# A change to a kernel

A Trainium2 kernel in Tile for eight cores. Each change is traced through the code before it is run; then its result is given, and at the end why.

## The inputs

From the reference program:

~~~python
kernel_name = 'mk_adj_resnorm_d2_adj_r2_68d674'
_drawn_inputs = setup_float32
def setup_float32(seed: int=0):
    np.random.seed(seed)
    _w = jnp.asarray
    def _rec_inputs():
        import jax
        import jax.numpy as jnp
        _gk = jax.random.key(0)
        x = -0.000929 + 1 * jax.random.normal(jax.random.fold_in(_gk, 1), (8192, 64), jnp.float32)
        _a = jax.random.bernoulli(jax.random.fold_in(_gk, 2), 0.000488281, (8192, 8192))
        _a = jnp.logical_or(_a, jnp.swapaxes(_a, -1, -2))
        _a = jnp.logical_or(_a, jnp.eye(8192, dtype=bool))
        _af = _a.astype(jnp.float32)
        adj = _af
        return (x, adj)
    x, adj = _rec_inputs()
    def _L0_gnn_setup():
        import jax, jax.numpy as jnp
        import numpy as np
        N = 8192
        D_IN = 64
        D_OUT = 64
        EDGE_P = 0.002
        key = jax.random.key(0)
        kx, ka, kw = jax.random.split(key, 3)
        X = jax.random.normal(kx, (N, D_IN), dtype=jnp.float32)
        adj = (jax.random.uniform(ka, (N, N)) < EDGE_P).astype(jnp.float32)
        W = jax.random.normal(kw, (D_OUT, 2 * D_IN), dtype=jnp.float32) * (1.0 / np.sqrt(2 * D_IN))
        return {'X': X, 'adj': adj, 'W': W}
    _L0_gnn_all = _L0_gnn_setup()
    _L0_gnn_in = {k: v for k, v in _L0_gnn_all.items() if k in ('W',)}
    del _L0_gnn_all
    def _L1_gnn_setup():
        import jax, jax.numpy as jnp
        import numpy as np
        N = 8192
        IN_C = 64
        OUT_C = 64
        key = jax.random.key(0)
        k1, k2, k3 = jax.random.split(key, 3)
        x = jax.random.normal(k1, (N, IN_C), dtype=jnp.float32)
        adj = jax.random.uniform(k2, (N, N), dtype=jnp.float32)
        scale = jnp.sqrt(6.0 / (IN_C + OUT_C))
        weight = jax.random.uniform(k3, (IN_C, OUT_C), dtype=jnp.float32, minval=-scale, maxval=scale)
        return {'x': x, 'adj': adj, 'weight': weight}
    _L1_gnn_all = _L1_gnn_setup()
    _L1_gnn_in = {k: v for k, v in _L1_gnn_all.items() if k in ('weight',)}
    del _L1_gnn_all
    return {'x': x, 'adj': adj, 'L0_gnn_W': _L0_gnn_in['W'], 'L1_gnn_weight': _L1_gnn_in['weight']}
def setup_float32(seed=0):
    import zlib
    import numpy as np
    out = dict(_drawn_inputs(seed))
    spreads = {}
    factors = {}
    for name, (base, spread) in spreads.items():
        noise = np.random.default_rng([zlib.crc32(name.encode()), seed]).standard_normal(out[name].shape)
        drawn = base * np.exp(spread * noise) if base else spread * noise
        out[name] = jnp.asarray(drawn.astype(out[name].dtype))
    for name, factor in factors.items():
        out[name] = (out[name] * factor).astype(out[name].dtype)
    return out
def setup_inputs():
    return {k: jnp.asarray(v).astype(jnp.bfloat16) for k, v in setup_float32(0).items()}
~~~

## The kernel

This version passes the check below.

~~~python
from contextlib import ExitStack
from concourse import bass, mybir
from concourse.masks import make_identity
BF = mybir.dt.bfloat16
F32 = mybir.dt.float32
ALU = mybir.AluOpType
ACTF = mybir.ActivationFunctionType
ET = mybir.EngineType
N, D, R = 8192, 64, 8
NT = 8
NCH = 64
EPS = 1e-5
GROUPS = [list(range(8))]
def input_shard_spec():
    return {}
def kernel(tc, ins, outs):
    nc = tc.nc
    x, adj, W, Wg = ins["x"], ins["adj"], ins["L0_gnn_W"], ins["L1_gnn_weight"]
    out = outs[0]
    pid = nc.gpsimd.partition_id()
    with ExitStack() as st:
        big = st.enter_context(tc.sbuf_pool(name="big", bufs=1))
        shr = st.enter_context(tc.sbuf_pool(name="shr", bufs=1))
        work = st.enter_context(tc.sbuf_pool(name="work", bufs=2))
        stage = st.enter_context(tc.sbuf_pool(name="stage", bufs=5))
        pT = st.enter_context(tc.psum_pool(name="pT", bufs=2))
        pL = st.enter_context(tc.psum_pool(name="pL", bufs=2))
        pM = st.enter_context(tc.psum_pool(name="pM", bufs=2))
        pA = st.enter_context(tc.psum_pool(name="pA", bufs=1))
        xs = shr.tile([128, R, NT * D], BF, name="xs", tag="s0")
        sT = shr.tile([128, R, 4, 128], BF, name="sT", tag="s1")
        wsb = big.tile([D, 2 * D], BF, name="wsb")
        wg = big.tile([D, D], BF, name="wg")
        at = [big.tile([128, 32, 128, 2], BF, name=f"at{t}") for t in range(NT)]
        ident = big.tile([128, 128], BF, name="ident")
        identf = big.tile([128, 128], F32, name="identf")
        ye = big.tile([128, NCH, 66], BF, name="ye")
        wt = big.tile([128, 2, 2 * D], BF, name="wt")
        wcc = big.tile([D, D], BF, name="wcc")
        xm = big.tile([128, NT, D], BF, name="xm")
        sx = big.tile([128, 4, 128], BF, name="sx")
        xw1 = big.tile([128, NT, D], F32, name="xw1")
        x1 = big.tile([128, NT, D], F32, name="x1")
        zm = [big.tile([128, 1, D], BF, name=f"zm{t}") for t in range(NT)]
        ym = big.tile([128, NT, D], BF, name="ym")
        epst = big.tile([128, 1], F32, name="epst")
        with tc.manual_schedule(engines={ET.PE, ET.SP, ET.DVE, ET.Activation}):
            xv = x[:, :].rearrange("(g r kp t) f -> g kp r (t f)", g=4, r=R, t=NT)
            nc.scalar.dma_start(out=wsb[:], in_=W[:, :])
            nc.scalar.dma_start(out=wg[:], in_=Wg[:, :])
            for g in range(4):
                nc.sync.dma_start(out=xs[32 * g:32 * g + 32, :, :], in_=xv[g])
                if g == 1:
                    pid_sp = nc.sync.partition_id()
            nc.vector.memset(epst[:], EPS)
            warm = work.tile([128, 1], F32, name="warm")
            nc.scalar.activation(warm[:], epst[:], ACTF.Sqrt)
            pieces = {}
            def rows_of(t, ib):
                rows = adj[bass.ds(pid_sp * 256 + 2048 * ib, 256), :]
                return rows.rearrange("(kp t) (g c) -> t g kp c", t=NT, g=4)[t]
            def load(t, halves=1):
                for h in range(halves):
                    w = 2048 // halves
                    for ib in range(4):
                        s = stage.tile([128, w], BF, name="stg")
                        nc.sync.dma_start(out=s[:], in_=rows_of(t, ib)[:, :, h * w:(h + 1) * w])
                        pieces[t, h, ib] = (s, w)
            def flip(t, ib, h=0):
                s, w = pieces[t, h, ib]
                nr = w // 256
                iv = s[:].bitcast(F32).rearrange("p (r k b) -> p r b k", r=nr, b=4)
                of = at[t][:, h * nr * 4:(h + 1) * nr * 4, :, :].rearrange("p a i two -> p a (i two)").bitcast(F32)
                ov = of[:, :, ib * 32:(ib + 1) * 32].rearrange("p (r b) i -> p r b i", b=4)
                nc.vector.transpose(ov, iv)
            for t in range(NT):
                load(t, 2 if t == NT - 1 else 1)
            make_identity(nc, ident[:])
            nc.gpsimd.tensor_copy(identf[:], ident[:])
            nc.gpsimd.memset(ye[:, :, 64:66], 1.0)
            cen = work.tile([D, D], F32, name="cen")
            nc.vector.tensor_scalar(cen[:], ident[0:D, 0:D], 1.0 / D, None, op0=ALU.subtract)
            pw3 = pM.tile([128, 2 * D], BF, name="pm")
            for h in range(2):
                for w in range(2):
                    nc.tensor.transpose(pw3[h * D:(h + 1) * D, w * D:(w + 1) * D], wsb[:, w * D:(w + 1) * D], ident[0:D, 0:D])
            nc.vector.memset(wt[:], 0.0)
            for h in range(2):
                for w in range(2):
                    nc.vector.tensor_copy(wt[h * D:(h + 1) * D, w, h * D:(h + 1) * D], pw3[h * D:(h + 1) * D, w * D:(w + 1) * D])
            def xtr(r2):
                pt = pT.tile([128, 8, 128], BF, name="pt")
                for k in range(8):
                    nc.tensor.transpose(pt[:, k, :], xs[:, r2 * 2 + k // 4, (k % 4) * 128:(k % 4 + 1) * 128], ident[:])
                eng = nc.vector.tensor_copy if r2 == 1 else nc.scalar.copy
                eng(sT[:, r2 * 2:r2 * 2 + 2, :, :].rearrange("p r q k -> p (r q) k"), pt[:])
            def ymm(r2):
                for r in range(2 * r2, 2 * r2 + 2):
                    py = pM.tile([128, 8, D], F32, name="pm")
                    for k in range(4):
                        nc.tensor.matmul(py[:, 2 * k:2 * k + 2, :], lhsT=sT[:, r, k, :], rhs=wt[:, 1, :], start=True, stop=True)
                    nc.scalar.copy(ye[:, r * 8:r * 8 + 8, 0:D], py[:])
            wf = work.tile([D, D], F32, name="wf")
            nc.scalar.copy(wf[:], wg[:])
            pw = pM.tile([128, 128], F32, name="pm")
            nc.tensor.matmul(pw[0:D, 0:D], lhsT=wf[:], rhs=cen[:], start=True, stop=True)
            wtc = work.tile([D, D], F32, name="wtc")
            nc.scalar.copy(wtc[:], pw[0:D, 0:D])
            xtr(0)
            pw2 = pM.tile([128, 128], F32, name="pm")
            nc.tensor.matmul(pw2[0:D, 0:D], lhsT=wtc[:], rhs=cen[:], start=True, stop=True)
            nc.scalar.copy(wcc[:], pw2[0:D, 0:D])
            xtr(1)
            ymm(0)
            xtr(2)
            ymm(1)
            xtr(3)
            ymm(2)
            ymm(3)
            nc.gpsimd.tensor_copy(sx[:].rearrange("p q k -> p (q k)"),
                                  sT[:].rearrange("p r q k -> p r (q k)")[:, bass.ds(pid, 1), :].rearrange("p a k -> p (a k)"))
            nc.gpsimd.tensor_copy(xm[:].rearrange("p t f -> p (t f)"),
                                  xs[:, bass.ds(pid, 1), :].rearrange("p a k -> p (a k)"))
            def xw1_mm():
                py = pM.tile([128, 8, D], F32, name="pm")
                for k in range(4):
                    nc.tensor.matmul(py[:, 2 * k:2 * k + 2, :], lhsT=sx[:, k, :], rhs=wt[:, 0, :], start=True, stop=True)
                nc.scalar.copy(xw1[:], py[:])
            zall = shr.tile([128, R, NT, D], BF, name="zall", tag="s0")
            yall = shr.tile([128, R, NT, D], BF, name="yall", tag="s1")
            def lhs(t, r, tau):
                return at[t][:, r * 4 + tau // 2, :, tau % 2]
            pas, us = {}, {}
            def l1(t, rs):
                if t not in pas:
                    pas[t] = pL.tile([128, 66], F32, name="pa")
                for r in rs:
                    for tau in range(NT):
                        nc.tensor.matmul(pas[t][:, 0:65], lhsT=lhs(t, r, tau), rhs=ye[:, r * 8 + tau, 0:65],
                                         start=(r == 0 and tau == 0), stop=(r == R - 1 and tau == NT - 1))
            def postA(t, fast=False):
                pa = pas[t]
                deg = work.tile([128, 1], F32, name="deg")
                nc.vector.tensor_scalar(deg[:], pa[:, 64:65], 1.0, None, op0=ALU.max)
                nc.vector.reciprocal(deg[:], deg[:])
                h = work.tile([128, D], F32, name="h")
                nc.vector.scalar_tensor_tensor(h[:], pa[:, 0:D], deg[:], xw1[:, t, :], op0=ALU.mult, op1=ALU.add)
                ub = work.tile([128, D], BF, name="ub")
                nc.vector.scalar_tensor_tensor(ub[:], h[:], 0.0, xm[:, t, :], op0=ALU.max, op1=ALU.add)
                u = work.tile([128, D], F32, name="u")
                rstd = work.tile([128, 1], F32, name="rstd")
                eng = nc.vector if fast else nc.gpsimd
                nc.vector.scalar_tensor_tensor(u[:], h[:], 0.0, xm[:, t, :], op0=ALU.max, op1=ALU.add)
                mv = work.tile([128, 2], F32, name="mv")
                if fast:
                    st6 = work.tile([128, 6], F32, name="st6")
                    nc.vector.bn_stats(st6[:], u[:])
                    nc.vector.bn_aggr(mv[:], st6[:])
                us[t] = (ub, u, mv, rstd)
            def post_tr(t, fast=False):
                ub, u, mv, rstd = us[t]
                pt = pM.tile([128, 128], BF, name="pm")
                nc.tensor.transpose(pt[0:D, :], ub[:], ident[:])
                uT = work.tile([D, 128], BF, name="uT")
                if fast:
                    nc.scalar.activation(rstd[:], mv[:, 1:2], ACTF.Sqrt, bias=epst[:], scale=1.0)
                    nc.vector.tensor_copy(uT[:], pt[0:D, :])
                else:
                    nc.scalar.copy(uT[:], pt[0:D, :])
                    junk = work.tile([128, D], F32, name="junk")
                    nc.scalar.activation(junk[:], u[:], ACTF.Identity, scale=-1.0 / D, accum_out=mv[:, 0:1])
                    junk = work.tile([128, D], F32, name="junk")
                    nc.scalar.activation(junk[:], u[:], ACTF.Square, bias=mv[:, 0:1], accum_out=mv[:, 1:2])
                    nc.scalar.activation(rstd[:], mv[:, 1:2], ACTF.Sqrt, bias=epst[:], scale=1.0 / D)
                us[t] += (uT,)
            def post_mm(t):
                ub, u, mv, rstd, uT = us[t]
                pz = pM.tile([128, D], F32, name="pm")
                nc.tensor.matmul(pz[:], lhsT=uT[:], rhs=wcc[:], start=True, stop=True)
                us[t] += (pz,)
            def postB(t, fast=False):
                ub, u, mv, rstd, uT, pz = us[t]
                nc.vector.reciprocal(rstd[:], rstd[:])
                if fast:
                    nc.vector.tensor_scalar(zm[t][:, 0, :], pz[:], rstd[:], None, op0=ALU.mult)
                else:
                    nc.scalar.activation(zm[t][:, 0, :], pz[:], ACTF.Copy, scale=rstd[:])
            def post_x1(t, fast=False):
                ub, u, mv, rstd, uT, pz = us[t]
                nc.gpsimd.tensor_scalar(x1[:, t, :], u[:], mv[:, 0:1], rstd[:],
                                        op0=ALU.subtract if fast else ALU.add, op1=ALU.mult)
            acc = [pA.tile([128, 4, D], F32, name=f"acc{g}") for g in range(2)]
            started = [False, False]
            left = {(t, tau) for t in range(NT) for tau in range(NT)}
            def l2(units):
                for t, tau in units:
                    left.remove((t, tau))
                    g = t // 4
                    done = not any(q[0] // 4 == g for q in left)
                    for r in range(R):
                        nc.tensor.matmul(acc[g][:, t % 4, :], lhsT=lhs(t, r, tau), rhs=zall[:, r, tau, :],
                                         start=not started[g], stop=done and r == R - 1, skip_group_check=True)
                        started[g] = True
            def l2_x1(t):
                g = t // 4
                nc.tensor.matmul(acc[g][:, t % 4, :], lhsT=identf[:], rhs=x1[:, t, :], start=not started[g], stop=False,
                                 skip_group_check=True)
                started[g] = True
            def avail(tmax, taumax):
                return sorted((q for q in left if q[0] <= tmax and q[1] <= taumax), key=lambda q: (q[1], q[0]))
            with tc.collective(replica_groups=GROUPS, shared_outs=[zall[:], yall[:]], sems=NT + 2) as cc:
                def send(dst, src, k):
                    inc = cc.remote_dma_broadcast_einops(dst, src, remote_sem=cc.sems[k], repeat="R p t f -> S p R t f")
                    cc.wait_inc(cc.sems[k], inc, acquire=[dst])
                def send_z(t):
                    send(zall[:, :, t:t + 1, :], zm[t][:], t)
                L = NT - 1
                for t in range(NT):
                    p = t - 1
                    if t == 0:
                        for ib in range(4):
                            flip(0, ib)
                        l1(0, range(R))
                        xw1_mm()
                        continue
                    safe = avail(p, p - 2)
                    l2(safe[:4])
                    if t < L:
                        flip(t, 0)
                        flip(t, 1)
                        if t < 5:
                            flip(t, 2)
                    else:
                        for ib in range(4):
                            flip(t, ib, 0)
                    postA(p)
                    post_tr(p)
                    l2(safe[4:6])
                    post_mm(p)
                    if t < L:
                        flip(t, 3 if t < 5 else 2)
                        postB(p)
                        if t >= 5:
                            flip(t, 3)
                        send_z(p)
                        post_x1(p)
                        l2(avail(p, p - 1))
                        l1(t, range(R))
                        l2_x1(p)
                    else:
                        l1(t, range(4))
                        flip(t, 0, 1)
                        flip(t, 1, 1)
                        postB(p)
                        send_z(p)
                        post_x1(p)
                        flip(t, 2, 1)
                        flip(t, 3, 1)
                        l2(avail(p, p - 1))
                        l2_x1(p)
                        l1(t, range(4, 8))
                postA(L, True)
                fill = avail(L, L - 1)
                l2(fill[:4])
                post_tr(L, True)
                l2(fill[4:5])
                post_mm(L)
                postB(L, True)
                send_z(L)
                post_x1(L, True)
                l2(fill[5:])
                l2_x1(L)
                t = L
                for g in range(2):
                    l2(avail(4 * g + 3, t))
                    sq = work.tile([128, 4, D], F32, name="sq")
                    ss = work.tile([128, 4], F32, name="ss")
                    for q in range(4):
                        nc.scalar.activation(sq[:, q, :], acc[g][:, q, :], ACTF.Square, accum_out=ss[:, q:q + 1])
                    rs = work.tile([128, 4], F32, name="rs")
                    nc.scalar.activation(rs[:], ss[:], ACTF.Sqrt, bias=epst[:], scale=1.0 / D)
                    nc.vector.reciprocal(rs[:], rs[:])
                    nc.vector.tensor_tensor(ym[:, 4 * g:4 * g + 4, :], acc[g][:], rs[:].unsqueeze(2).to_broadcast([128, 4, D]), op=ALU.mult)
                    send(yall[:, :, 4 * g:4 * g + 4, :], ym[:, 4 * g:4 * g + 4, :], NT + g)
            ov = out[:, :].rearrange("(g r kp t) f -> g kp r (t f)", g=4, r=R, t=NT)
            for h in range(2):
                for g in range(4):
                    (nc.sync if g % 2 == 0 else nc.scalar).dma_start(
                        out=ov[g][:, :, h * 256:(h + 1) * 256],
                        in_=yall[32 * g:32 * g + 32, :, 4 * h:4 * h + 4, :].rearrange("p r t f -> p r (t f)"))
~~~

## The check

Each version is built for the chip and then run in the instruction-level simulator with its race detector on. The run must end, and the outputs must be finite and agree with the reference within bounds. A version can fail by a data race, a semaphore race, a deadlock, NaN or inf, wrong values, a read of memory that it has not written, or a refusal by the build. The simulator fills memory that was never written with NaN and refuses most reads of bytes that still belong to an earlier tile. Tile gives a tile its slot at its first write; tiles of one tag take their slots in the order in which the code first writes them, while other ready work may be reordered; a deadlock over slots is found when the kernel is built. The race detector takes semaphore waits and drains, with what follows from them, as order. Queue order serves between TensorE's matmuls and transposes, except in the row-tile case below; on another engine it does not order a compute instruction's write after an earlier compute instruction's read, whatever the distance. It also counts as data races, when nothing orders them, two engines on one PSUM bank and 32-partition quadrant, reads included; two matmuls from different row tiles of one tiling mode into one bank and quadrant; and two Pool instructions in which different Q7 cores both read or both write the same 16 partitions, the cores being counted from each operand's start partition. A wait on an engine's compute instruction covers its earlier compute instructions. Most reads of SBUF or PSUM bytes last written under another tensor's name are refused, padding included.

## Change 1, to the kernel above

~~~diff
--- before.py
+++ after.py
@@ -1,6 +1,8 @@
 from contextlib import ExitStack
 from concourse import bass, mybir
+from concourse.libnrt import PhysicalAddress
 from concourse.masks import make_identity
+from concourse.replica_groups import get_dma_mask_from_physical, logical_to_physical_core_id
 BF = mybir.dt.bfloat16
 F32 = mybir.dt.float32
 ALU = mybir.AluOpType
@@ -127,7 +129,7 @@
                     nc.tensor.matmul(py[:, 2 * k:2 * k + 2, :], lhsT=sx[:, k, :], rhs=wt[:, 0, :], start=True, stop=True)
                 nc.scalar.copy(xw1[:], py[:])
             zall = shr.tile([128, R, NT, D], BF, name="zall", tag="s0")
-            yall = shr.tile([128, R, NT, D], BF, name="yall", tag="s1")
+            yall = shr.tile([128, 2, R, 4 * D], BF, name="yall", tag="s1")
             def lhs(t, r, tau):
                 return at[t][:, r * 4 + tau // 2, :, tau % 2]
             pas, us = {}, {}
@@ -281,10 +283,24 @@
                     nc.scalar.activation(rs[:], ss[:], ACTF.Sqrt, bias=epst[:], scale=1.0 / D)
                     nc.vector.reciprocal(rs[:], rs[:])
                     nc.vector.tensor_tensor(ym[:, 4 * g:4 * g + 4, :], acc[g][:], rs[:].unsqueeze(2).to_broadcast([128, 4, D]), op=ALU.mult)
-                    send(yall[:, :, 4 * g:4 * g + 4, :], ym[:, 4 * g:4 * g + 4, :], NT + g)
+                for arm in tc.SwitchCoreId([ET.Pool], n=256):
+                    rank = arm.logical % 8
+                    root = logical_to_physical_core_id(arm.logical - rank, arm.node_id_4, trn_type="TRN2")
+                    pa = PhysicalAddress.from_phys(root)
+                    mask = get_dma_mask_from_physical(int(arm) % 128, root)
+                    for g in range(2):
+                        cc.remote_dma(yall[:, g, rank, :], ym[:, 4 * g:4 * g + 4, :].rearrange("p t f -> p (t f)"),
+                                      remote_sem=cc.sems[NT + g], pid=pa.pnc, routing_id=pa.rid, dma_engine_mask=mask)
+                    if rank == 0:
+                        inc = 0
+                        for q in range(8):
+                            ps = logical_to_physical_core_id(arm.logical + q, arm.node_id_4, trn_type="TRN2")
+                            inc += bin(get_dma_mask_from_physical(ps, root)).count("1")
+                        for g in range(2):
+                            cc.wait_inc(cc.sems[NT + g], inc, acquire=[yall[:, g]])
             ov = out[:, :].rearrange("(g r kp t) f -> g kp r (t f)", g=4, r=R, t=NT)
             for h in range(2):
                 for g in range(4):
                     (nc.sync if g % 2 == 0 else nc.scalar).dma_start(
                         out=ov[g][:, :, h * 256:(h + 1) * 256],
-                        in_=yall[32 * g:32 * g + 32, :, 4 * h:4 * h + 4, :].rearrange("p r t f -> p r (t f)"))
+                        in_=yall[32 * g:32 * g + 32, h, :, :])
~~~

### Trace

1. The diff, hunk by hunk.
 - Imports: `PhysicalAddress`, `get_dma_mask_from_physical`, `logical_to_physical_core_id`.
 - `yall` goes from `[128, R, NT, D]` to `[128, 2, R, 4 * D]`, still tag `s1` of pool `shr`, one slot.
 - The `send(yall...)` inside the `g` loop goes, with its `wait_inc` on `cc.sems[NT + g]`.
 - After the loop, `tc.SwitchCoreId([ET.Pool], n=256)` gives each core an arm. The arm sends two `remote_dma` copies to `root`, and only the `rank == 0` arm waits on semaphores 8 and 9.
 - The store reads `yall[32 * g:32 * g + 32, h, :, :]`.

2. Space and shape of `yall`. The old size is 8 * 8 * 64 * 2 = 8192 bytes per partition. The new size is 2 * 8 * 256 * 2 = 8192 bytes. `sT`, its predecessor under `s1`, has 8 * 4 * 128 * 2 = 8192 bytes. The slot size is unchanged, and the two tensors cover exactly the same bytes.

3. Does the new layout give the store the right elements? For `h`, the output wants columns `h * 256:(h + 1) * 256` of `(t f)`, which are t = 4h..4h+3. For half g, the sender writes `ym[:, 4 * g:4 * g + 4, :]` flattened as `p (t f)` into `yall[:, g, rank, :]`, 256 elements.
 - h=0, r=0: `yall[.., 0, 0, :]` holds t=0..3 of rank 0.
 - h=0, r=4: rank 4, t=0..3.
 - h=1, r=7: rank 7, t=4..7.
 The store's input is `[32, 8, 256]` and its target `ov[g][:, :, ...]` is `[32, 8, 256]`. On a core whose `yall` is full, the mapping is right.

4. The operands of `remote_dma`. Source and destination are SBUF, bf16, 128 partitions in dim 0, with one contiguous run of 512 bytes per partition. The source is `ym`, written by the two `nc.vector.tensor_tensor` instructions. Both precede the switch in the code, so Tile has a tracked write to order the send after. No PSUM and no cast is involved. The destinations of different ranks are disjoint in dim 2, and the halves are disjoint in dim 1, so no two senders meet in one byte.

5. The count at the root. Could semaphore 8 or 9 be waited on with a wrong total? `inc` sums the popcount of `get_dma_mask_from_physical(ps, root)` for q=0..7. Each sender uses `get_dma_mask_from_physical(int(arm) % 128, root)` as its engine mask. If `int(arm) % 128` is the physical core of that arm, the q-th term is the q-th sender's engine count. For rank 0, `arm.logical + q` runs over the group's eight cores. The Trainium skill says a DMA's engines finish independently and the semaphore counts them, so a total over all senders is the form required. The printed lines do not show how `remote_dma` counts internally; nothing in them contradicts the sum. Semaphores 8 and 9 each have one use only, so no later stream can fill the count.

6. Could a sender write into the root while the root still reads `sT` through the same slot? The last readers of `sT` are `ymm(3)` and the Pool copy into `sx`, both before the collective. `shared_outs=[zall[:], yall[:]]` hands both tensors to the collective as a whole, so readiness is announced for `yall` as for `zall`. In addition, every core's final values need `zall` rows from core 0's own layer-1 blocks, which come after its `ymm` matmuls and, through `xw1`, after the `sx` copy. No early overwrite is found.

7. The removed waits. Before the change, `send` was executed by every core: a broadcast into all eight copies of `yall`, then `cc.wait_inc(cc.sems[k], inc, acquire=[dst])` on every core. Thus each core's own `yall` had been written and acquired before the store. After the change, who writes `yall` on core 3?
 - Core 0's two copies go to `root`, core 0.
 - Core 3's copies go to `pid=pa.pnc`, computed from `arm.logical - rank`, again core 0.
 - Core 7's copies also go to core 0.
 No copy names core 3 as its destination, and no local instruction writes `yall`. The same holds for cores 1 to 7.

8. Who still reads `yall` on core 3? The store loop `for h in range(2): for g in range(4):` stands outside the switch and has no rank test. Each core therefore issues eight DMAs, from `yall[0:32, 0]` to `yall[96:128, 1]`, over all 8192 bytes of each partition. Is there a line that skips these on a non-root core? The only rank test is `if rank == 0:` in the arm, and it encloses only the `inc` sum and `wait_inc`. None skips the store.

9. What lies in those bytes on core 3? Tag `s1` has one slot, and `sT` filled it through `eng(sT[:, r2 * 2:r2 * 2 + 2, ...], pt[:])` for r2=0..3: all eight r, all 128 partitions, 8192 bytes. Nothing writes them later on that core. The store reads them under the name `yall`, while their last writer was `sT`. The check refuses most reads of bytes last written under another tensor's name. On core 0 all 16 blocks (2 halves times 8 ranks) arrive and are acquired, so core 0 alone is clean.

10. Could this show as wrong values instead? If the stale read were allowed, cores 1 to 7 would store transposed x as their `out`, which matters only if their outputs are compared. The refusal comes at the read itself, before any comparison. It needs no particular timing, since on seven of the eight cores the bytes are never written under the name `yall`.

11. Weighing. Layout, space, operands and the semaphore sum hold on the printed lines; the mask helpers' behaviour stays unseen. The unguarded store on cores 1 to 7 reads a tile that no one writes there, in a slot still holding `sT`, on every schedule. The forecast is a refused read of another tile's bytes, ahead of any value mismatch. The remaining uncertainty is whether such a read on non-root cores is checked when only the root's result is meant to count.

Verdict before the run: it reads memory that it has not written, or goes out of bounds (chance of passing: 22 in 100).

### Result

The version read memory that it had not written, or went out of bounds.

~~~text
concourse.bass_interp.WorkerFailure: Worker process crashed during simulation: 2 (exit code 1), 3 (exit code 1), 4 (exit code 1), 5 (exit code 1), 6 (exit code 1), 7 (exit code 1), 8 (exit code 1)
Worker 2 raised RuntimeError: Attempt to read data for sbuf tensor yall_354 (id: 78) accessed memory that's potentially conflicting with
- sT_121 (line 33, id: 7)
(The other workers' errors are in this exception's `raised`, and on stderr.)
~~~

## Trying a fix

Steps 7 to 9 found this fault: workers 2 to 8, likely the seven cores that are not root, are refused the `yall_354` read because the bytes are still `sT_121`'s. The store needs the root's guard, so it moves into the `rank == 0` arm, on Pool, the switch's only engine.

~~~diff
--- before.py
+++ after.py
@@ -299,8 +299,8 @@
                         for g in range(2):
                             cc.wait_inc(cc.sems[NT + g], inc, acquire=[yall[:, g]])
-            ov = out[:, :].rearrange("(g r kp t) f -> g kp r (t f)", g=4, r=R, t=NT)
-            for h in range(2):
-                for g in range(4):
-                    (nc.sync if g % 2 == 0 else nc.scalar).dma_start(
-                        out=ov[g][:, :, h * 256:(h + 1) * 256],
-                        in_=yall[32 * g:32 * g + 32, h, :, :])
+                        ov = out[:, :].rearrange("(g r kp t) f -> g kp r (t f)", g=4, r=R, t=NT)
+                        for h in range(2):
+                            for g in range(4):
+                                nc.gpsimd.dma_start(
+                                    out=ov[g][:, :, h * 256:(h + 1) * 256],
+                                    in_=yall[32 * g:32 * g + 32, h, :, :])
~~~

Only the root now reads `yall`, and each read inside its arm waits for that arm's full count on semaphore 8 or 9. The other seven cores only send. Two risks remain: the check may want `out` from every core, which a gather to one root cannot supply, and ordinary DMAs inside a Pool arm may meet a build rule. The element mapping and the counts are unchanged, so a pass is more likely than not. Chance of passing: 77 in 100.

The patched version passed the check.

The run confirms that the guarded store passes, and that the check does not need `out` from the other seven cores; it was not run on a chip. The patch cures the fault. It gives up issuing the stores from two engines; a switch that also lists SP and Activation might keep that, untried. "workers 2 to 8 ... are refused the `yall_354` read" is too wide: only worker 2's error is printed.

## Why change 1 failed

The rule that decides is the check's: most reads of bytes last written under another tensor's name are refused, the store's read of `yall` among them. Before the change every core's `yall` was filled by the two broadcasts of each of the eight cores and acquired before the store, so an unguarded store was sound.

On a chip the read would not fault by anything printed: the non-root cores would store leftover transposed x where the old kernel stored the result. The root's output is complete. In the patched version those cores store nothing.

The trace in hindsight. The forecast was right, and steps 7 to 9 decided it. The size recount in step 2 holds. The closing doubt, whether such a read "on non-root cores is checked", is settled: seven workers crashed. Step 1 is loose in saying that the `rank == 0` arm waits: `cc.wait_inc` only declares the count, and it is the later reads of `yall` that wait for it. Step 5 rested on the unprinted mask helpers and on the counting inside `remote_dma`; the failing run does not settle it, but the patched version keeps those lines and passes. No second fault showed.

To carry over. When a broadcast becomes a gather to one core, check each remaining reader of the destination on the cores that no longer receive anything, and what tile last filled that slot there.
